# A change to a kernel

A Trainium2 kernel in Tile for eight cores. Each change is traced through the code before it is run; then its result is given, and at the end why.

## The reference

~~~python
import numpy as np
import jax
import jax.numpy as jnp
def _softmax(x, axis=-1):
    return jax.nn.softmax(x, axis=axis)
def _gelu(x):
    return jax.nn.gelu(x, approximate=True)
def _silu(x):
    return jax.nn.silu(x)
def _sigmoid(x):
    return jax.nn.sigmoid(x)
def _layernorm(x, axis=-1, eps=1e-05):
    m = jnp.mean(x, axis=axis, keepdims=True)
    v = jnp.var(x, axis=axis, keepdims=True)
    return (x - m) / jnp.sqrt(v + eps)
def _scatter_add(tgt, idx, src, axis=0):
    return tgt.at[idx].add(src)
def _segment_sum(src, seg, n):
    return jax.ops.segment_sum(src, seg, n)
kernel_name = 'mk_prb_d1_jaxref_r8_2b400a'
def setup_float32(seed: int=0):
    np.random.seed(seed)
    _w = jnp.asarray
    def _L0_attn_setup():
        import jax, jax.numpy as jnp
        import numpy as np
        B, S, D, H, F = (4, 1024, 128, 16, 64)
        DK = D // H
        EPS = 1e-06
        def _heads(x, W, b):
            y = jnp.einsum('bsd,de->bse', x, W) + b
            return y.reshape(x.shape[0], x.shape[1], H, DK).transpose(0, 2, 1, 3)
        key = jax.random.key(0)
        ks = jax.random.split(key, 6)
        scale = 1.0 / np.sqrt(D)
        x = jax.random.normal(ks[0], (B, S, D), dtype=jnp.float32)
        Wq = jax.random.normal(ks[1], (D, D), dtype=jnp.float32) * scale
        Wk = jax.random.normal(ks[2], (D, D), dtype=jnp.float32) * scale
        Wv = jax.random.normal(ks[3], (D, D), dtype=jnp.float32) * scale
        Wo = jax.random.normal(ks[4], (D, D), dtype=jnp.float32) * scale
        rw = jax.random.normal(ks[5], (H, DK, F), dtype=jnp.float32) / np.sqrt(DK)
        zb = jnp.zeros((D,), dtype=jnp.float32)
        return {'x': x, 'Wq': Wq, 'bq': zb, 'Wk': Wk, 'bk': zb, 'Wv': Wv, 'bv': zb, 'Wo': Wo, 'bo': zb, 'rw': rw}
    _L0_attn_in = _L0_attn_setup()
    def _L0_ffn_setup():
        import jax, jax.numpy as jnp
        import numpy as np
        E, H, I = (8, 128, 512)
        B, S = (4, 256)
        key = jax.random.key(0)
        k0, k1, k2, k3 = jax.random.split(key, 4)
        s = 0.02
        return {'hidden_states': jax.random.normal(k0, (B, S, H), dtype=jnp.float32), 'w1': jax.random.normal(k1, (E, H, I), dtype=jnp.float32) * s, 'b1': jnp.zeros((E, I), dtype=jnp.float32), 'w2': jax.random.normal(k2, (E, I, H), dtype=jnp.float32) * s, 'b2': jnp.zeros((E, H), dtype=jnp.float32), 'wr': jax.random.normal(k3, (H, E), dtype=jnp.float32) * s, 'br': jnp.zeros((E,), dtype=jnp.float32)}
    _L0_ffn_in = _L0_ffn_setup()
    _d = {'L0_attn_x': _L0_attn_in['x'], 'L0_attn_Wq': _L0_attn_in['Wq'], 'L0_attn_bq': _L0_attn_in['bq'], 'L0_attn_Wk': _L0_attn_in['Wk'], 'L0_attn_bk': _L0_attn_in['bk'], 'L0_attn_Wv': _L0_attn_in['Wv'], 'L0_attn_bv': _L0_attn_in['bv'], 'L0_attn_Wo': _L0_attn_in['Wo'], 'L0_attn_bo': _L0_attn_in['bo'], 'L0_attn_rw': _L0_attn_in['rw'], 'L0_ffn_w1': _L0_ffn_in['w1'], 'L0_ffn_b1': _L0_ffn_in['b1'], 'L0_ffn_w2': _L0_ffn_in['w2'], 'L0_ffn_b2': _L0_ffn_in['b2'], 'L0_ffn_wr': _L0_ffn_in['wr'], 'L0_ffn_br': _L0_ffn_in['br']}
    _x0 = _d['L0_attn_x']
    _d['L0_attn_x'] = jax.random.normal(jax.random.fold_in(jax.random.key(0), 1), (16, 256, 128), dtype=_x0.dtype)
    del _x0
    return _d
def reference_float32(L0_attn_x, L0_attn_Wq, L0_attn_bq, L0_attn_Wk, L0_attn_bk, L0_attn_Wv, L0_attn_bv, L0_attn_Wo, L0_attn_bo, L0_attn_rw, L0_ffn_w1, L0_ffn_b1, L0_ffn_w2, L0_ffn_b2, L0_ffn_wr, L0_ffn_br):
    def _L0_attn_ref(x, Wq, bq, Wk, bk, Wv, bv, Wo, bo, rw):
        import jax, jax.numpy as jnp
        import numpy as np
        B, S, D, H, F = (4, 1024, 128, 16, 64)
        DK = D // H
        EPS = 1e-06
        def _heads(x, W, b):
            y = jnp.einsum('bsd,de->bse', x, W) + b
            return y.reshape(x.shape[0], x.shape[1], H, DK).transpose(0, 2, 1, 3)
        q = _heads(x, Wq, bq)
        k = _heads(x, Wk, bk)
        v = _heads(x, Wv, bv)
        qp = jax.nn.relu(jnp.einsum('bhsd,hdf->bhsf', q, rw)) + EPS
        kp = jax.nn.relu(jnp.einsum('bhsd,hdf->bhsf', k, rw)) + EPS
        kv = jnp.einsum('bhsf,bhsd->bhfd', kp, v)
        qkv = jnp.einsum('bhsf,bhfd->bhsd', qp, kv)
        norm = jnp.einsum('bhsf,bhf->bhs', qp, kp.sum(axis=2))
        out = qkv / (norm[..., None] + EPS)
        out = out.transpose(0, 2, 1, 3).reshape(x.shape[0], x.shape[1], D)
        return jnp.einsum('bsd,de->bse', out, Wo) + bo
    def _L0_ffn_ref(hidden_states, w1, b1, w2, b2, wr, br):
        import jax, jax.numpy as jnp
        import numpy as np
        E, H, I = (8, 128, 512)
        B, S = (4, 256)
        b, s, h = hidden_states.shape
        x = hidden_states.reshape(-1, h)
        logits = x @ wr + br
        probs = jax.nn.softmax(logits, axis=-1)
        top_p, top_i = jax.lax.top_k(probs, 2)
        gate = top_p[:, 0] / (top_p[:, 0] + top_p[:, 1])
        top1 = top_i[:, 0]
        out = jnp.zeros_like(x)
        n_experts = w1.shape[0]
        for e in range(n_experts):
            hmid = jax.nn.gelu(x @ w1[e] + b1[e], approximate=False)
            hout = hmid @ w2[e] + b2[e]
            mask = top1 == e
            out = out + jnp.where(mask[:, None], hout * gate[:, None], 0.0)
        return out.reshape(b, s, h)
    x = L0_attn_x
    xn = _layernorm(x, axis=-1)
    x = x + _L0_attn_ref(xn, L0_attn_Wq, L0_attn_bq, L0_attn_Wk, L0_attn_bk, L0_attn_Wv, L0_attn_bv, L0_attn_Wo, L0_attn_bo, L0_attn_rw) + _L0_ffn_ref(xn, L0_ffn_w1, L0_ffn_b1, L0_ffn_w2, L0_ffn_b2, L0_ffn_wr, L0_ffn_br)
    return x
_drawn_inputs = setup_float32
def setup_float32(seed=0):
    import zlib
    import numpy as np
    out = dict(_drawn_inputs(seed))
    spreads = {'L0_attn_bq': (0.0, 0.8),
     'L0_attn_bk': (0.0, 0.8),
     'L0_attn_bv': (0.0, 0.1),
     'L0_attn_bo': (0.0, 0.1),
     'L0_ffn_b1': (0.0, 0.636),
     'L0_ffn_b2': (0.0, 0.1),
     'L0_ffn_br': (0.0, 0.1)}
    factors = {}
    for name, (base, spread) in spreads.items():
        noise = np.random.default_rng([zlib.crc32(name.encode()), seed]).standard_normal(out[name].shape)
        drawn = base * np.exp(spread * noise) if base else spread * noise
        out[name] = jnp.asarray(drawn.astype(out[name].dtype))
    for name, factor in factors.items():
        out[name] = (out[name] * factor).astype(out[name].dtype)
    return out
def setup_inputs():
    return {k: jnp.asarray(v).astype(jnp.bfloat16) for k, v in setup_float32(0).items()}
def reference(**inputs):
    out = reference_float32(**{k: v.astype(jnp.float32) for k, v in inputs.items()})
    return jax.tree.map(lambda v: v.astype(jnp.bfloat16), out)
~~~

## The kernel

This version passes the check below.

~~~python
import concourse.bass as bass
import concourse.tile as tile
from concourse import mybir
from concourse.libnrt import ArmIdentity, get_dma_mask_from_physical
F32 = mybir.dt.float32
F16 = mybir.dt.float16
BF = mybir.dt.bfloat16
I32 = mybir.dt.int32
U16 = mybir.dt.uint16
ACTF = mybir.ActivationFunctionType
OP = mybir.AluOpType
AX = mybir.AxisListType
PE, ACT, DVE = mybir.EngineType.PE, mybir.EngineType.Activation, mybir.EngineType.DVE
POOL, SP = mybir.EngineType.Pool, mybir.EngineType.SP
EPS = 1e-6
def input_shard_spec():
    return {"L0_attn_x": (("core_a", "core_b", "hbm"), None, None)}
def kernel(tc, ins, outs):
    nc = tc.nc
    x = ins["L0_attn_x"]
    out = outs[0]
    phys_of = {ArmIdentity(k, n=128).logical: ArmIdentity(k, n=128).pa for k in range(128)}
    with (
        tc.tile_pool(name="w", bufs=1) as wp,
        tc.tile_pool(name="ps", bufs=8, space=bass.MemoryType.PSUM) as pp,
    ):
        def sb(shape, dt, name):
            return wp.tile(shape, dt, name=name)
        def mm(shape=(128, 512), dt=F32, name="mm"):
            return pp.tile(list(shape), dt, name=name, tag="mm")
        order = tc.manual_schedule(engines={PE, ACT, DVE, POOL, SP})
        order.__enter__()
        xs = sb([128, 4, 128], BF, "xs")
        wr = sb([128, 8], BF, "wr")
        rwl = sb([128, 64], BF, "rwl")
        brb = sb([128, 8], BF, "brb")
        bqk = sb([128, 2], BF, "bqk")
        brow = sb([128, 256], BF, "brow")
        b1p = sb([128, 512], BF, "b1p")
        b2p = sb([128, 128], BF, "b2p")
        w1 = sb([128, 8, 512], BF, "w1")
        w2 = sb([128, 8, 512], BF, "w2")
        W = {k: sb([128, 128], BF, k) for k in ("Wk", "Wq", "Wv", "Wo")}
        def ldw(k):
            nc.sync.dma_start(out=W[k][:], in_=ins["L0_attn_" + k][:, :])
        nc.sync.dma_start(out=xs[:].rearrange("p (b j) d -> p b (j d)", b=2), in_=x.rearrange("b (p j) d -> p b (j d)", p=128))
        with nc.allow_non_contiguous_dma(reason="small"):
            nc.scalar.dma_start(out=wr[:], in_=ins["L0_ffn_wr"][:, :])
            nc.scalar.dma_start(out=brb[:], in_=ins["L0_ffn_br"].rearrange("(o d) -> o d", o=1).to_broadcast([128, 8]))
            ldw("Wk")
            nc.sync.dma_start(out=rwl[:], in_=ins["L0_attn_rw"].rearrange("h k f -> (h k) f"))
            nc.sync.dma_start(out=bqk[:, 1:2], in_=ins["L0_attn_bk"].rearrange("(p o) -> p o", o=1))
            ldw("Wq")
            ldw("Wv")
            nc.sync.dma_start(out=bqk[:, 0:1], in_=ins["L0_attn_bq"].rearrange("(p o) -> p o", o=1))
        for g in range(2):
            nc.sync.dma_start(out=w1[:, g * 4:g * 4 + 4, :], in_=ins["L0_ffn_w1"][g * 4:g * 4 + 4].rearrange("e k i -> k e i"))
        ldw("Wo")
        for g in range(2):
            nc.sync.dma_start(out=w2[:, g * 4:g * 4 + 4, :].rearrange("p e (c d) -> p e c d", c=4), in_=ins["L0_ffn_w2"][g * 4:g * 4 + 4].rearrange("e (p c) d -> p e c d", p=128))
        w1v = w1[:].rearrange("k e (p c) -> k e c p", c=4)
        w2v = w2[:].rearrange("p e (c d) -> p e c d", c=4)
        b1v = b1p[:].rearrange("k (p c) -> k c p", c=4)
        ones = sb([128, 512], BF, "ones")
        nc.vector.memset(ones[:], 1.0)
        epst = sb([128, 1], F32, "epst")
        nc.vector.memset(epst[:], 1e-5)
        ltp = sb([128, 4, 128], BF, "ltp")
        nc.vector.memset(ltp[:], 0.0)
        epsm = sb([128, 128], BF, "epsm")
        nc.vector.memset(epsm[:], EPS)
        vaug = sb([128, 4, 16, 9], BF, "vaug")
        nc.vector.memset(vaug[:].rearrange("p c h d -> p (c h) d")[:, :, 8:9], 1.0)
        nc.vector.memset(brow[:], 0.0)
        nc.vector.memset(b1p[:], 0.0)
        nc.vector.memset(b2p[:], 0.0)
        cm = sb([128, 128], BF, "cm")
        nc.gpsimd.memset(cm[:], -1.0 / 128)
        ident = sb([128, 128], BF, "ident")
        nc.gpsimd.memset(ident[:], 1.0)
        nc.gpsimd.affine_select(out=ident[:], in_=ident[:], pattern=[[-1, 128]], compare_op=OP.is_equal, fill=0.0, base=0, channel_multiplier=1)
        nc.gpsimd.affine_select(out=cm[:], in_=cm[:], pattern=[[-1, 128]], compare_op=OP.not_equal, fill=127.0 / 128, base=0, channel_multiplier=1)
        ec = sb([128, 9], F32, "ec")
        nc.gpsimd.iota(ec[:], pattern=[[1, 9]], base=0, channel_multiplier=0, allow_small_or_imprecise_dtypes=True)
        tri = sb([128, 128], BF, "tri")
        nc.gpsimd.memset(tri[:], 1.0)
        nc.gpsimd.affine_select(out=tri[:], in_=tri[:], pattern=[[1, 128]], compare_op=OP.is_gt, fill=0.0, base=0, channel_multiplier=-1)
        hm = sb([128, 16], BF, "hm")
        nc.gpsimd.memset(hm[:], 1.0)
        nc.gpsimd.affine_select(out=hm[:], in_=hm[:], pattern=[[-8, 16]], compare_op=OP.is_ge, fill=0.0, base=0, channel_multiplier=1)
        nc.gpsimd.affine_select(out=hm[:], in_=hm[:], pattern=[[8, 16]], compare_op=OP.is_ge, fill=0.0, base=7, channel_multiplier=-1)
        BD = sb([128, 16, 64], BF, "BD")
        nc.gpsimd.tensor_tensor(out=BD[:], in0=rwl[:].unsqueeze(1).to_broadcast([128, 16, 64]), in1=hm[:].unsqueeze(2).to_broadcast([128, 16, 64]), op=OP.mult)
        bd = BD[:].rearrange("p h f -> p (h f)")
        iot = sb([128, 512], F16, "iot")
        nc.gpsimd.iota(iot[:], pattern=[[1, 512]], base=0, channel_multiplier=0, allow_small_or_imprecise_dtypes=True)
        sel0 = sb([128, 128], BF, "sel0")
        nc.gpsimd.memset(sel0[:], 1.0)
        nc.gpsimd.affine_select(out=sel0[:], in_=sel0[:], pattern=[[0, 128]], compare_op=OP.is_equal, fill=0.0, base=0, channel_multiplier=1)
        nc.gpsimd.dma_start(out=brow[0:1, 0:128], in_=ins["L0_attn_bv"].rearrange("(o d) -> o d", o=1))
        for k in (0, 32):
            nc.gpsimd.dma_start(out=b1p[k:k + 8, :], in_=ins["L0_ffn_b1"][:, :])
        m2 = sb([128, 2], F32, "m2")
        nc.gpsimd.memset(m2[:], 1.0)
        nc.gpsimd.affine_select(out=m2[:, 0:1], in_=m2[:, 0:1], pattern=[[0, 1]], compare_op=OP.is_gt, fill=0.0, base=64, channel_multiplier=-1)
        nc.gpsimd.affine_select(out=m2[:, 1:2], in_=m2[:, 1:2], pattern=[[0, 1]], compare_op=OP.is_ge, fill=0.0, base=-64, channel_multiplier=1)
        nc.gpsimd.dma_start(out=brow[0:1, 128:256], in_=ins["L0_attn_bo"].rearrange("(o d) -> o d", o=1))
        for k in (0, 32):
            nc.gpsimd.dma_start(out=b2p[k:k + 8, :], in_=ins["L0_ffn_b2"][:, :])
        nc.gpsimd.tensor_scalar(out=b1p[32:64, :], in0=b1p[32:64, :], scalar1=-1.0, scalar2=None, op0=OP.mult)
        junk = mm()
        for i in range(24):
            nc.tensor.matmul(junk[:, 0:128], lhsT=ones[:, 0:128], rhs=ones[:, 0:128], start=True, stop=True)
        lp = mm((128, 5, 8))
        nc.tensor.matmul(lp[:, 4, :], lhsT=cm[:], rhs=wr[:], start=True, stop=True)
        wh = sb([128, 8], BF, "wh")
        wl = sb([128, 8], BF, "wl")
        nc.scalar.activation(out=wh[:], in_=lp[:, 4, :], func=ACTF.Copy)
        xTp = mm(dt=BF)
        for c in range(4):
            nc.tensor.transpose(xTp[:, c * 128:(c + 1) * 128], xs[:, c, :], ident[:])
        xT = sb([128, 512], BF, "xT")
        nc.scalar.activation(out=xT[:], in_=xTp[:], func=ACTF.Copy)
        st = sb([128, 4, 6], F32, "st")
        mv = sb([128, 4, 2], F32, "mv")
        for c in range(4):
            nc.vector.bn_stats(out=st[:, c, :], in_=xs[:, c, :])
        nc.vector.tensor_tensor(out=wl[:], in0=lp[:, 4, :], in1=wh[:], op=OP.subtract)
        for c in range(4):
            nc.vector.bn_aggr(out=mv[:, c, :], in_=st[:, c, :])
        rstd = sb([128, 4], F32, "rstd")
        nc.scalar.activation(out=rstd[:], in_=mv[:, :, 1], func=ACTF.Sqrt, bias=epst[:, 0:1])
        dum = sb([128, 1], F32, "dum")
        nc.scalar.activation(out=dum[:], in_=epst[:], func=ACTF.Gelu)
        nc.vector.reciprocal(out=rstd[:], in_=rstd[:])
        lq = mm((128, 4, 8))
        for c in range(4):
            nc.tensor.matmul(lq[:, c, :], lhsT=xT[:, c * 128:(c + 1) * 128], rhs=wh[:], start=True, stop=False)
            nc.tensor.matmul(lq[:, c, :], lhsT=xT[:, c * 128:(c + 1) * 128], rhs=wl[:], start=False, stop=True)
        xn = sb([128, 4, 128], BF, "xn")
        xnTp = mm(dt=BF)
        def norm(c):
            nc.vector.tensor_scalar(out=xn[:, c, :], in0=xs[:, c, :], scalar1=mv[:, c, 0:1], scalar2=rstd[:, c:c + 1], op0=OP.subtract, op1=OP.mult)
            nc.tensor.transpose(xnTp[:, c * 128:(c + 1) * 128], xn[:, c, :], ident[:])
        L = sb([128, 4, 8], F32, "L")
        norm(0)
        nc.vector.tensor_tensor(out=L[:], in0=lq[:], in1=rstd[:].unsqueeze(2).to_broadcast([128, 4, 8]), op=OP.mult)
        norm(1)
        nc.vector.tensor_tensor(out=L[:], in0=L[:], in1=brb[:].unsqueeze(1).to_broadcast([128, 4, 8]), op=OP.add)
        m8 = sb([128, 4, 8], F32, "m8")
        ix = sb([128, 4, 8], U16, "ix")
        norm(2)
        for c in range(4):
            nc.vector.max(out=m8[:, c, :], in_=L[:, c, :])
        norm(3)
        for c in range(4):
            nc.vector.max_index(out=ix[:, c, :], in_max=m8[:, c, :], in_values=L[:, c, :])
        M = sb([128, 4, 8], BF, "M")
        nc.vector.tensor_tensor(out=ltp[:, :, 0:8], in0=ix[:, :, 0:1].to_broadcast([128, 4, 8]), in1=ec[:, 0:8].unsqueeze(1).to_broadcast([128, 4, 8]), op=OP.is_lt)
        nc.vector.tensor_tensor(out=M[:], in0=ix[:, :, 0:1].to_broadcast([128, 4, 8]), in1=ec[:, 0:8].unsqueeze(1).to_broadcast([128, 4, 8]), op=OP.is_equal)
        nc.vector.tensor_tensor(out=ltp[:, :, 32:40], in0=ix[:, :, 0:1].to_broadcast([128, 4, 8]), in1=ec[:, 1:9].unsqueeze(1).to_broadcast([128, 4, 8]), op=OP.is_lt)
        xnT = sb([128, 512], BF, "xnT")
        nc.scalar.activation(out=xnT[:], in_=xnTp[:], func=ACTF.Copy)
        qT = sb([128, 512], BF, "qT")
        kT = sb([128, 512], BF, "kT")
        kp = sb([128, 4, 1024], BF, "kp")
        qp = sb([128, 8, 512], BF, "qp")
        kvb = sb([128, 2, 8, 2, 9], BF, "kvb")
        att = sb([128, 4, 16, 8], BF, "att")
        va = vaug[:].rearrange("p c h d -> p c (h d)")
        def proj(t, wn, i):
            p = mm()
            nc.tensor.matmul(p[:], lhsT=W[wn][:], rhs=xnT[:], start=True, stop=True)
            nc.scalar.activation(out=t[:], in_=p[:], func=ACTF.Identity, bias=bqk[:, i:i + 1])
        def vproj():
            p = mm()
            for c in range(4):
                nc.tensor.matmul(p[:, c * 128:(c + 1) * 128], lhsT=sel0[:], rhs=brow[:, 0:128], start=True, stop=False)
                nc.tensor.matmul(p[:, c * 128:(c + 1) * 128], lhsT=xnT[:, c * 128:(c + 1) * 128], rhs=W["Wv"][:], start=False, stop=True)
            nc.scalar.activation(out=vaug[:].rearrange("p c h d -> p (c h) d")[:, :, 0:8], in_=p[:].rearrange("p (g d) -> p g d", d=8), func=ACTF.Copy)
        def relu(o, i, act):
            if act:
                nc.scalar.activation(out=o, in_=i, func=ACTF.Relu)
            else:
                nc.vector.tensor_scalar_max(out=o, in0=i, scalar1=0.0)
        def kfeat(c, hf, act):
            p = mm()
            nc.tensor.matmul(p[:], lhsT=kT[:, c * 128:(c + 1) * 128], rhs=bd[:, hf * 512:(hf + 1) * 512], start=True, stop=True)
            relu(kp[:, c, hf * 512:(hf + 1) * 512], p[:], act)
        def qfeat(j, act):
            p = mm()
            nc.tensor.matmul(p[:], lhsT=bd[:, j * 128:(j + 1) * 128], rhs=qT[:], start=True, stop=True)
            relu(qp[:, j, :], p[:], act)
        def kvmat(b):
            kvp = mm((128, 144))
            for c in (2 * b, 2 * b + 1):
                nc.tensor.matmul(kvp[:], lhsT=epsm[:], rhs=va[:, c, :], start=(c == 2 * b), stop=False, skip_group_check=True)
            for c in (2 * b, 2 * b + 1):
                for j in range(8):
                    nc.tensor.matmul(kvp[:, j * 18:(j + 1) * 18], lhsT=kp[:, c, j * 128:(j + 1) * 128], rhs=va[:, c, j * 18:(j + 1) * 18], start=False, stop=(j == 7 and c == 2 * b + 1), skip_group_check=True)
            nc.vector.tensor_tensor(out=kvb[:, b], in0=kvp[:].rearrange("p (j t d) -> p j t d", t=2, d=9), in1=m2[:].unsqueeze(1).unsqueeze(3).to_broadcast([128, 8, 2, 9]), op=OP.mult)
        def qkv(b):
            kb = kvb[:, b].rearrange("p j t d -> p (j t d)")
            op_ = mm((128, 2, 144))
            for cc in range(2):
                c = 2 * b + cc
                nc.tensor.matmul(op_[:, cc, :], lhsT=epsm[:], rhs=kb, start=True, stop=False, skip_group_check=True)
                for j in range(8):
                    nc.tensor.matmul(op_[:, cc, j * 18:(j + 1) * 18], lhsT=qp[:, j, c * 128:(c + 1) * 128], rhs=kb[:, j * 18:(j + 1) * 18], start=False, stop=(j == 7), skip_group_check=True)
            o4 = op_[:].rearrange("p c (h d) -> p c h d", d=9)
            rn = sb([128, 2, 16], F32, f"rn{b}")
            nc.vector.tensor_scalar_add(out=rn[:], in0=o4[:, :, :, 8], scalar1=EPS)
            nc.vector.reciprocal(out=rn[:], in_=rn[:])
            nc.vector.tensor_tensor(out=att[:, 2 * b:2 * b + 2], in0=o4[:, :, :, 0:8], in1=rn[:].unsqueeze(3).to_broadcast([128, 2, 16, 8]), op=OP.mult)
        q = mm((128, 64))
        qv = q[:, 0:32].rearrange("p (c e) -> p c e", e=8)
        for c in range(4):
            nc.tensor.matmul(qv, lhsT=ones[:, 0:128], rhs=ltp[:, c, 0:8].unsqueeze(1).to_broadcast([128, 4, 8]), start=(c == 0), stop=False, skip_group_check=True)
        for c in range(3):
            nc.tensor.matmul(qv[:, c + 1:4, :], lhsT=ones[:, 0:128], rhs=M[:, c, :].unsqueeze(1).to_broadcast([128, 3 - c, 8]), start=False, stop=False, skip_group_check=True)
        nc.tensor.matmul(qv, lhsT=tri[:], rhs=M[:], start=False, stop=False, skip_group_check=True)
        for c in range(4):
            nc.tensor.matmul(q[:, 40:41], lhsT=ltp[:, c, :], rhs=ones[:, 0:1], start=False, stop=(c == 3), skip_group_check=True)
        proj(kT, "Wk", 1)
        proj(qT, "Wq", 0)
        mq = sb([128, 4, 8], F32, "mq")
        nc.vector.tensor_tensor(out=mq[:], in0=qv, in1=M[:], op=OP.mult)
        row = sb([1, 2, 9], F32, "row")
        nc.vector.memset(row[:, 0, 8:9], 512.0)
        nc.vector.memset(row[:, 1, 8:9], 0.0)
        nc.vector.tensor_copy(out=row[0:1, 0, 0:8], in_=q[0:1, 0:8])
        pos = sb([128, 4], F32, "pos")
        nc.vector.tensor_reduce(out=pos[:], in_=mq[:], axis=AX.X, op=OP.add)
        nc.vector.tensor_scalar(out=row[0:1, 1, 0:8], in0=q[0:1, 0:8], scalar1=-1.0, scalar2=512.0, op0=OP.mult, op1=OP.add)
        thr = sb([128, 1], F32, "thr")
        nc.vector.tensor_copy(out=thr[:], in_=q[:, 40:41])
        P = sb([128, 4, 512], BF, "P")
        for c in range(4):
            nc.vector.tensor_scalar(out=P[:, c, :], in0=iot[:], scalar1=pos[:, c:c + 1], scalar2=None, op0=OP.is_equal)
        nums = sb([1, 10], I32, "nums")
        z = sb([1, 2, 9], F32, "z")
        n2 = sb([1, 2], F32, "n2")
        nc.vector.tensor_scalar(out=z[:], in0=row[:], scalar1=0.0, scalar2=None, op0=OP.is_equal)
        nc.vector.tensor_scalar_max(out=nums[0:1, 0:3], in0=row[0:1, 0, 2:5], scalar1=1.0)
        nc.vector.tensor_scalar_max(out=nums[0:1, 3:6], in0=row[0:1, 1, 4:7], scalar1=1.0)
        nc.vector.tensor_reduce(out=n2[:], in_=z[:], axis=AX.X, op=OP.add)
        nc.vector.scalar_tensor_tensor(out=z[:], in0=z[:], scalar=1000.0, in1=row[:], op0=OP.mult, op1=OP.add)
        nc.vector.tensor_scalar(out=nums[0:1, 8:9], in0=n2[0:1, 0:1], scalar1=-1.0, scalar2=None, op0=OP.add)
        nc.vector.tensor_scalar(out=nums[0:1, 9:10], in0=n2[0:1, 1:2], scalar1=-1.0, scalar2=8.0, op0=OP.mult, op1=OP.add)
        nc.vector.tensor_reduce(out=nums[0:1, 6:8], in_=z[:], axis=AX.X, op=OP.min)
        oh = sb([128, 512], BF, "oh")
        nc.vector.tensor_scalar(out=oh[:], in0=iot[:], scalar1=thr[:, 0:1], scalar2=None, op0=OP.is_ge)
        vproj()
        kfeat(0, 0, True)
        kfeat(0, 1, True)
        kfeat(1, 0, True)
        kfeat(1, 1, True)
        xsp = mm()
        for c in range(4):
            nc.tensor.matmul(xsp[:], lhsT=xn[:, c, :], rhs=P[:, c, :], start=(c == 0), stop=(c == 3))
        xsT = sb([128, 512], BF, "xsT")
        nc.vector.tensor_copy(out=xsT[:, 0:256], in_=xsp[:, 0:256])
        nc.scalar.activation(out=xsT[:, 256:512], in_=xsp[:, 256:512], func=ACTF.Copy)
        why = "clamped to the window by the max and min above"
        _, fe = nc.values_load_multi_w_load_instructions(nums[0:1, 8:10], engines=[POOL], min_val=0, max_val=7, skip_runtime_bounds_check_because=why)
        wf1 = sb([128, 2, 512], BF, "wf1")
        wf2 = sb([128, 2, 512], BF, "wf2")
        for s in range(2):
            nc.gpsimd.tensor_copy(out=wf1[:, s, :], in_=w1[:, bass.ds(fe[s], 1), :].squeeze(1))
        for s in range(2):
            nc.gpsimd.tensor_copy(out=wf2[:, s, :], in_=w2[:, bass.ds(fe[s], 1), :].squeeze(1))
        nc.gpsimd.tensor_scalar(out=b2p[32:64, :], in0=b2p[32:64, :], scalar1=-1.0, scalar2=None, op0=OP.mult)
        wf1v = wf1[:].rearrange("k e (p c) -> k e c p", c=4)
        wf2v = wf2[:].rearrange("p e (c d) -> p e c d", c=4)
        g = sb([128, 4], F32, "g")
        nc.vector.tensor_tensor(out=g[:], in0=m8[:, :, 0], in1=m8[:, :, 1], op=OP.subtract)
        nc.scalar.activation(out=g[:], in_=g[:], func=ACTF.Tanh, scale=0.5)
        nc.vector.tensor_scalar(out=g[:], in0=g[:], scalar1=0.5, scalar2=0.5, op0=OP.mult, op1=OP.add)
        kfeat(2, 0, True)
        kfeat(2, 1, False)
        kfeat(3, 0, True)
        kfeat(3, 1, False)
        _, nv = nc.values_load_multi_w_load_instructions(nums[0:1, 0:8], engines=[PE], min_val=1, max_val=512, skip_runtime_bounds_check_because=why)
        regs = [nc.tensor.shape_register(i) for i in range(8)]
        passes = [(3, 2, 0), (2, 1, 0), (1, 0, 0), (4, 3, 1), (5, 4, 1), (6, 5, 1), ("f", 6, 0), ("f", 7, 1)]
        sides = [0, 0, 0, 1, 1, 1, 0, 1]
        for k in (0, 4):
            nc.tensor.move_shape(regs[k:k + 4], [[(-1 if sides[i] else 1, nv[i])] for i in range(k, k + 4)])
        def win(a, i, side):
            return (a[:, ::-1] if side else a).shape_from_register(regs[i])
        PT = sb([128, 4, 512], BF, "PT")
        def ptrans(s, act):
            tp = mm(dt=BF)
            for c in range(4):
                nc.tensor.transpose(tp[:, c * 128:(c + 1) * 128], P[:, c, s * 128:(s + 1) * 128], ident[:])
            if act:
                nc.scalar.activation(out=PT[:, s, :], in_=tp[:], func=ACTF.Copy)
            else:
                nc.vector.tensor_copy(out=PT[:, s, :], in_=tp[:])
        h = sb([128, 4, 512], BF, "h")
        def up(c):
            p = mm()
            for (e, i, side) in passes:
                lw = wf1v[:, side, c, :] if e == "f" else w1v[:, e, c, :]
                nc.tensor.matmul(win(p[:], i, side), lhsT=lw, rhs=win(xsT[:], i, side), start=True, stop=False, skip_group_check=True)
                nc.tensor.matmul(win(p[:], i, side), lhsT=b1v[:, c, :], rhs=win(oh[:], i, side), start=False, stop=True, skip_group_check=True)
            nc.scalar.activation(out=h[:, c, :], in_=p[:], func=ACTF.Gelu)
        ptrans(0, False)
        ptrans(1, True)
        kvmat(0)
        kvmat(1)
        qfeat(0, False)
        qfeat(1, True)
        up(0)
        qfeat(2, False)
        qfeat(3, True)
        up(1)
        qfeat(4, False)
        qfeat(5, False)
        up(2)
        qfeat(6, False)
        qfeat(7, False)
        up(3)
        ptrans(2, False)
        ptrans(3, True)
        qkv(0)
        qkv(1)
        yp = mm()
        for (e, i, side) in passes:
            for c in range(4):
                lw = wf2v[:, side, c, :] if e == "f" else w2v[:, e, c, :]
                nc.tensor.matmul(win(yp[:], i, side), lhsT=lw, rhs=win(h[:, c, :], i, side), start=(c == 0), stop=(c == 3), skip_group_check=True)
        attT = sb([128, 512], BF, "attT")
        atp = mm(dt=BF)
        for c in range(4):
            nc.tensor.transpose(atp[:, c * 128:(c + 1) * 128], att[:, c].rearrange("p h d -> p (h d)"), ident[:])
        nc.scalar.activation(out=attT[:], in_=atp[:], func=ACTF.Copy)
        yT = sb([128, 512], BF, "yT")
        nc.vector.tensor_copy(out=yT[:, 0:256], in_=yp[:, 0:256])
        nc.scalar.activation(out=yT[:, 256:512], in_=yp[:, 256:512], func=ACTF.Copy)
        acc = mm()
        nc.tensor.matmul(acc[:], lhsT=ident[:], rhs=xs[:].rearrange("p c d -> p (c d)"), start=True, stop=False, skip_group_check=True)
        for c in range(4):
            nc.tensor.matmul(acc[:, c * 128:(c + 1) * 128], lhsT=sel0[:], rhs=brow[:, 128:256], start=False, stop=False, skip_group_check=True)
            nc.tensor.matmul(acc[:, c * 128:(c + 1) * 128], lhsT=attT[:, c * 128:(c + 1) * 128], rhs=W["Wo"][:], start=False, stop=(c == 3), skip_group_check=True)
        ys = sb([128, 4, 128], BF, "ys")
        ysp = [mm((128, 256)) for _ in range(2)]
        for s in range(4):
            o = ysp[s // 2][:, (s % 2) * 128:(s % 2) * 128 + 128]
            nc.tensor.matmul(o, lhsT=oh[:, s * 128:(s + 1) * 128], rhs=b2p[:], start=True, stop=False, skip_group_check=True)
            nc.tensor.matmul(o, lhsT=yT[:, s * 128:(s + 1) * 128], rhs=ident[:], start=False, stop=True, skip_group_check=True)
        nc.vector.tensor_copy(out=ys[:, 0:2, :].rearrange("p c d -> p (c d)"), in_=ysp[0][:])
        nc.scalar.activation(out=ys[:, 2:4, :].rearrange("p c d -> p (c d)"), in_=ysp[1][:], func=ACTF.Copy)
        res = sb([128, 4, 128], F32, "res")
        nc.scalar.activation(out=res[:].rearrange("p c d -> p (c d)"), in_=acc[:], func=ACTF.Copy)
        fin = sb([128, 4, 128], BF, "fin")
        ob = [mm((128, 256)) for _ in range(2)]
        for c in range(4):
            o = ob[c // 2][:, (c % 2) * 128:(c % 2) * 128 + 128]
            for s in range(4):
                nc.tensor.matmul(o, lhsT=PT[:, s, c * 128:(c + 1) * 128], rhs=ys[:, s, :], start=(s == 0), stop=(s == 3))
            if c % 2:
                for d in (c - 1, c):
                    nc.vector.scalar_tensor_tensor(out=fin[:, d, :], in0=ob[c // 2][:, (d % 2) * 128:(d % 2) * 128 + 128], scalar=g[:, d:d + 1], in1=res[:, d, :], op0=OP.mult, op1=OP.add)
        order.__exit__(None, None, None)
        gath = sb([128, 8, 512], BF, "gath")
        f2 = fin[:].rearrange("p c d -> p (c d)")
        ov = out.rearrange("(r b) (p j) d -> p r b (j d)", b=2, p=128)
        gv = gath[:].rearrange("p r (b e) -> p r b e", b=2)
        with tc.collective(replica_groups=[list(range(8))], shared_outs=[gath[:]], sems=1) as cc:
            for arm in tc.SwitchCoreId([POOL, SP], n=128):
                r = arm.logical % 8
                dst = phys_of[arm.logical - r]
                if r:
                    mask = get_dma_mask_from_physical(arm.pa.phys, dst.phys)
                    cc.remote_dma(gath[:, r, :], f2, remote_sem=cc.sems[0], pid=dst.pnc, routing_id=dst.rid, dma_engine_mask=mask)
                else:
                    inc = sum(bin(get_dma_mask_from_physical(phys_of[arm.logical + k].phys, arm.pa.phys)).count("1") for k in range(1, 8))
                    nc.sync.dma_start(out=ov[:, 0], in_=fin[:].rearrange("p (b j) d -> p b (j d)", b=2))
                    cc.wait_entry_barrier(synchronizes=[gath[:]])
                    cc.wait_inc(cc.sems[0], inc, acquire=[gath[:]])
                    for k in range(1, 8):
                        nc.sync.dma_start(out=ov[:, k], in_=gv[:, k])
~~~

## The check

Each version is built for the chip and then run in the instruction-level simulator with its race detector on. The run must end, and the outputs must be finite and agree with the reference within bounds. A version can fail by a data race, a semaphore race, a deadlock, NaN or inf, wrong values, a read of memory that it has not written, or a refusal by the build. The simulator fills memory that was never written with NaN and refuses most reads of bytes that still belong to an earlier tile. Tile gives a tile its slot at its first write; tiles of one tag take their slots in the order in which the code first writes them, while other ready work may be reordered; a deadlock over slots is found when the kernel is built. The race detector takes semaphore waits and drains, with what follows from them, as order. Queue order serves between TensorE's matmuls and transposes, except in the row-tile case below; on another engine it does not order a compute instruction's write after an earlier compute instruction's read, whatever the distance. It also counts as data races, when nothing orders them, two engines on one PSUM bank and 32-partition quadrant, reads included; two matmuls from different row tiles of one tiling mode into one bank and quadrant; and two Pool instructions in which different Q7 cores both read or both write the same 16 partitions, the cores being counted from each operand's start partition. A wait on an engine's compute instruction covers its earlier compute instructions. Most reads of SBUF or PSUM bytes last written under another tensor's name are refused, padding included.

## Change 1, to the kernel above

~~~diff
--- before.py
+++ after.py
@@ -35,7 +35,8 @@
         rwl = sb([128, 64], BF, "rwl")
         brb = sb([128, 8], BF, "brb")
         bqk = sb([128, 2], BF, "bqk")
-        brow = sb([128, 256], BF, "brow")
+        bvb = sb([128, 128], BF, "bvb")
+        bob = sb([128, 128], BF, "bob")
         b1p = sb([128, 512], BF, "b1p")
         b2p = sb([128, 128], BF, "b2p")
         w1 = sb([128, 8, 512], BF, "w1")
@@ -44,34 +45,41 @@
         def ldw(k):
             nc.sync.dma_start(out=W[k][:], in_=ins["L0_attn_" + k][:, :])
         nc.sync.dma_start(out=xs[:].rearrange("p (b j) d -> p b (j d)", b=2), in_=x.rearrange("b (p j) d -> p b (j d)", p=128))
-        with nc.allow_non_contiguous_dma(reason="small"):
+        def bcast(k, n):
+            return ins[k].rearrange("(o d) -> o d", o=1).to_broadcast([128, n])
+        with nc.allow_non_contiguous_dma(reason="bias columns"):
             nc.scalar.dma_start(out=wr[:], in_=ins["L0_ffn_wr"][:, :])
-            nc.scalar.dma_start(out=brb[:], in_=ins["L0_ffn_br"].rearrange("(o d) -> o d", o=1).to_broadcast([128, 8]))
             ldw("Wk")
+            nc.scalar.dma_start(out=brb[:], in_=bcast("L0_ffn_br", 8))
             nc.sync.dma_start(out=rwl[:], in_=ins["L0_attn_rw"].rearrange("h k f -> (h k) f"))
-            nc.sync.dma_start(out=bqk[:, 1:2], in_=ins["L0_attn_bk"].rearrange("(p o) -> p o", o=1))
+            nc.scalar.dma_start(out=bqk[:, 1:2], in_=ins["L0_attn_bk"].rearrange("(p o) -> p o", o=1))
             ldw("Wq")
+            nc.scalar.dma_start(out=bqk[:, 0:1], in_=ins["L0_attn_bq"].rearrange("(p o) -> p o", o=1))
             ldw("Wv")
-            nc.sync.dma_start(out=bqk[:, 0:1], in_=ins["L0_attn_bq"].rearrange("(p o) -> p o", o=1))
+        nc.sync.dma_start(out=b1p[0:8, :], in_=ins["L0_ffn_b1"][:, :])
         for g in range(2):
             nc.sync.dma_start(out=w1[:, g * 4:g * 4 + 4, :], in_=ins["L0_ffn_w1"][g * 4:g * 4 + 4].rearrange("e k i -> k e i"))
+        nc.sync.dma_start(out=bvb[:], in_=bcast("L0_attn_bv", 128))
+        nc.sync.dma_start(out=bob[:], in_=bcast("L0_attn_bo", 128))
         ldw("Wo")
+        nc.sync.dma_start(out=b2p[0:8, :], in_=ins["L0_ffn_b2"][:, :])
         for g in range(2):
             nc.sync.dma_start(out=w2[:, g * 4:g * 4 + 4, :].rearrange("p e (c d) -> p e c d", c=4), in_=ins["L0_ffn_w2"][g * 4:g * 4 + 4].rearrange("e (p c) d -> p e c d", p=128))
         w1v = w1[:].rearrange("k e (p c) -> k e c p", c=4)
         w2v = w2[:].rearrange("p e (c d) -> p e c d", c=4)
         b1v = b1p[:].rearrange("k (p c) -> k c p", c=4)
-        ones = sb([128, 512], BF, "ones")
+        ones = sb([128, 128], BF, "ones")
         nc.vector.memset(ones[:], 1.0)
         epst = sb([128, 1], F32, "epst")
         nc.vector.memset(epst[:], 1e-5)
+        dum = sb([128, 2], F32, "dum")
+        nc.scalar.activation(out=dum[:, 0:1], in_=epst[:], func=ACTF.Sqrt)
         ltp = sb([128, 4, 128], BF, "ltp")
         nc.vector.memset(ltp[:], 0.0)
         epsm = sb([128, 128], BF, "epsm")
         nc.vector.memset(epsm[:], EPS)
         vaug = sb([128, 4, 16, 9], BF, "vaug")
         nc.vector.memset(vaug[:].rearrange("p c h d -> p (c h) d")[:, :, 8:9], 1.0)
-        nc.vector.memset(brow[:], 0.0)
         nc.vector.memset(b1p[:], 0.0)
         nc.vector.memset(b2p[:], 0.0)
         cm = sb([128, 128], BF, "cm")
@@ -89,28 +97,26 @@
         nc.gpsimd.memset(hm[:], 1.0)
         nc.gpsimd.affine_select(out=hm[:], in_=hm[:], pattern=[[-8, 16]], compare_op=OP.is_ge, fill=0.0, base=0, channel_multiplier=1)
         nc.gpsimd.affine_select(out=hm[:], in_=hm[:], pattern=[[8, 16]], compare_op=OP.is_ge, fill=0.0, base=7, channel_multiplier=-1)
-        BD = sb([128, 16, 64], BF, "BD")
-        nc.gpsimd.tensor_tensor(out=BD[:], in0=rwl[:].unsqueeze(1).to_broadcast([128, 16, 64]), in1=hm[:].unsqueeze(2).to_broadcast([128, 16, 64]), op=OP.mult)
+        h4 = sb([128, 4], BF, "h4")
+        nc.gpsimd.tensor_tensor(out=h4[:], in0=hm[:, 0:4], in1=hm[:, 4:8], op=OP.add)
+        nc.gpsimd.tensor_tensor(out=h4[:], in0=h4[:], in1=hm[:, 8:12], op=OP.add)
+        nc.gpsimd.tensor_tensor(out=h4[:], in0=h4[:], in1=hm[:, 12:16], op=OP.add)
+        BD = sb([128, 4, 64], BF, "BD")
+        nc.gpsimd.tensor_tensor(out=BD[:], in0=rwl[:].unsqueeze(1).to_broadcast([128, 4, 64]), in1=h4[:].unsqueeze(2).to_broadcast([128, 4, 64]), op=OP.mult)
         bd = BD[:].rearrange("p h f -> p (h f)")
         iot = sb([128, 512], F16, "iot")
         nc.gpsimd.iota(iot[:], pattern=[[1, 512]], base=0, channel_multiplier=0, allow_small_or_imprecise_dtypes=True)
-        sel0 = sb([128, 128], BF, "sel0")
-        nc.gpsimd.memset(sel0[:], 1.0)
-        nc.gpsimd.affine_select(out=sel0[:], in_=sel0[:], pattern=[[0, 128]], compare_op=OP.is_equal, fill=0.0, base=0, channel_multiplier=1)
-        nc.gpsimd.dma_start(out=brow[0:1, 0:128], in_=ins["L0_attn_bv"].rearrange("(o d) -> o d", o=1))
-        for k in (0, 32):
-            nc.gpsimd.dma_start(out=b1p[k:k + 8, :], in_=ins["L0_ffn_b1"][:, :])
         m2 = sb([128, 2], F32, "m2")
         nc.gpsimd.memset(m2[:], 1.0)
         nc.gpsimd.affine_select(out=m2[:, 0:1], in_=m2[:, 0:1], pattern=[[0, 1]], compare_op=OP.is_gt, fill=0.0, base=64, channel_multiplier=-1)
         nc.gpsimd.affine_select(out=m2[:, 1:2], in_=m2[:, 1:2], pattern=[[0, 1]], compare_op=OP.is_ge, fill=0.0, base=-64, channel_multiplier=1)
-        nc.gpsimd.dma_start(out=brow[0:1, 128:256], in_=ins["L0_attn_bo"].rearrange("(o d) -> o d", o=1))
-        for k in (0, 32):
-            nc.gpsimd.dma_start(out=b2p[k:k + 8, :], in_=ins["L0_ffn_b2"][:, :])
-        nc.gpsimd.tensor_scalar(out=b1p[32:64, :], in0=b1p[32:64, :], scalar1=-1.0, scalar2=None, op0=OP.mult)
+        xb = sb([128, 4, 128], F32, "xb")
+        nc.gpsimd.tensor_tensor(out=xb[:], in0=xs[:], in1=bob[:].unsqueeze(1).to_broadcast([128, 4, 128]), op=OP.add)
         junk = mm()
-        for i in range(24):
-            nc.tensor.matmul(junk[:, 0:128], lhsT=ones[:, 0:128], rhs=ones[:, 0:128], start=True, stop=True)
+        def warm(n):
+            for _ in range(n):
+                nc.tensor.matmul(junk[:, 0:128], lhsT=ones[:], rhs=ones[:], start=True, stop=True)
+        warm(17)
         lp = mm((128, 5, 8))
         nc.tensor.matmul(lp[:, 4, :], lhsT=cm[:], rhs=wr[:], start=True, stop=True)
         wh = sb([128, 8], BF, "wh")
@@ -119,6 +125,7 @@
         xTp = mm(dt=BF)
         for c in range(4):
             nc.tensor.transpose(xTp[:, c * 128:(c + 1) * 128], xs[:, c, :], ident[:])
+        warm(5)
         xT = sb([128, 512], BF, "xT")
         nc.scalar.activation(out=xT[:], in_=xTp[:], func=ACTF.Copy)
         st = sb([128, 4, 6], F32, "st")
@@ -130,13 +137,13 @@
             nc.vector.bn_aggr(out=mv[:, c, :], in_=st[:, c, :])
         rstd = sb([128, 4], F32, "rstd")
         nc.scalar.activation(out=rstd[:], in_=mv[:, :, 1], func=ACTF.Sqrt, bias=epst[:, 0:1])
-        dum = sb([128, 1], F32, "dum")
-        nc.scalar.activation(out=dum[:], in_=epst[:], func=ACTF.Gelu)
+        nc.scalar.activation(out=dum[:, 1:2], in_=epst[:], func=ACTF.Gelu)
         nc.vector.reciprocal(out=rstd[:], in_=rstd[:])
         lq = mm((128, 4, 8))
         for c in range(4):
             nc.tensor.matmul(lq[:, c, :], lhsT=xT[:, c * 128:(c + 1) * 128], rhs=wh[:], start=True, stop=False)
             nc.tensor.matmul(lq[:, c, :], lhsT=xT[:, c * 128:(c + 1) * 128], rhs=wl[:], start=False, stop=True)
+        warm(8)
         xn = sb([128, 4, 128], BF, "xn")
         xnTp = mm(dt=BF)
         def norm(c):
@@ -175,22 +182,22 @@
         def vproj():
             p = mm()
             for c in range(4):
-                nc.tensor.matmul(p[:, c * 128:(c + 1) * 128], lhsT=sel0[:], rhs=brow[:, 0:128], start=True, stop=False)
-                nc.tensor.matmul(p[:, c * 128:(c + 1) * 128], lhsT=xnT[:, c * 128:(c + 1) * 128], rhs=W["Wv"][:], start=False, stop=True)
-            nc.scalar.activation(out=vaug[:].rearrange("p c h d -> p (c h) d")[:, :, 0:8], in_=p[:].rearrange("p (g d) -> p g d", d=8), func=ACTF.Copy)
-        def relu(o, i, act):
-            if act:
-                nc.scalar.activation(out=o, in_=i, func=ACTF.Relu)
-            else:
-                nc.vector.tensor_scalar_max(out=o, in0=i, scalar1=0.0)
-        def kfeat(c, hf, act):
-            p = mm()
-            nc.tensor.matmul(p[:], lhsT=kT[:, c * 128:(c + 1) * 128], rhs=bd[:, hf * 512:(hf + 1) * 512], start=True, stop=True)
-            relu(kp[:, c, hf * 512:(hf + 1) * 512], p[:], act)
-        def qfeat(j, act):
-            p = mm()
-            nc.tensor.matmul(p[:], lhsT=bd[:, j * 128:(j + 1) * 128], rhs=qT[:], start=True, stop=True)
-            relu(qp[:, j, :], p[:], act)
+                nc.tensor.matmul(p[:, c * 128:(c + 1) * 128], lhsT=xnT[:, c * 128:(c + 1) * 128], rhs=W["Wv"][:], start=True, stop=True)
+            nc.vector.tensor_tensor(out=vaug[:, :, :, 0:8], in0=p[:].rearrange("p (c h d) -> p c h d", c=4, d=8), in1=bvb[:].rearrange("p (h d) -> p h d", d=8).unsqueeze(1).to_broadcast([128, 4, 16, 8]), op=OP.add)
+        def kfeat(b):
+            ps = [mm((128, 2, 256)) for _ in range(4)]
+            for c in range(2):
+                for r in range(4):
+                    t = (2 * b + c) * 128
+                    nc.tensor.matmul(ps[r][:, c, :], lhsT=kT[32 * r:32 * r + 32, t:t + 128], rhs=bd[32 * r:32 * r + 32, :], start=True, stop=True, skip_group_check=True)
+            for r in range(4):
+                nc.scalar.activation(out=kp[:, 2 * b:2 * b + 2, r * 256:(r + 1) * 256], in_=ps[r][:], func=ACTF.Relu)
+        def qfeat(k):
+            ps = [mm() for _ in range(4)]
+            for r in range(4):
+                nc.tensor.matmul(ps[r][:], lhsT=bd[32 * r:32 * r + 32, k * 128:(k + 1) * 128], rhs=qT[32 * r:32 * r + 32, :], start=True, stop=True)
+            for r in range(4):
+                nc.vector.tensor_scalar(out=qp[:, 2 * r + k, :], in0=ps[r][:], scalar1=0.0, scalar2=EPS, op0=OP.max, op1=OP.add)
         def kvmat(b):
             kvp = mm((128, 144))
             for c in (2 * b, 2 * b + 1):
@@ -204,9 +211,8 @@
             op_ = mm((128, 2, 144))
             for cc in range(2):
                 c = 2 * b + cc
-                nc.tensor.matmul(op_[:, cc, :], lhsT=epsm[:], rhs=kb, start=True, stop=False, skip_group_check=True)
                 for j in range(8):
-                    nc.tensor.matmul(op_[:, cc, j * 18:(j + 1) * 18], lhsT=qp[:, j, c * 128:(c + 1) * 128], rhs=kb[:, j * 18:(j + 1) * 18], start=False, stop=(j == 7), skip_group_check=True)
+                    nc.tensor.matmul(op_[:, cc, j * 18:(j + 1) * 18], lhsT=qp[:, j, c * 128:(c + 1) * 128], rhs=kb[:, j * 18:(j + 1) * 18], start=True, stop=True, skip_group_check=True)
             o4 = op_[:].rearrange("p c (h d) -> p c h d", d=9)
             rn = sb([128, 2, 16], F32, f"rn{b}")
             nc.vector.tensor_scalar_add(out=rn[:], in0=o4[:, :, :, 8], scalar1=EPS)
@@ -223,6 +229,7 @@
             nc.tensor.matmul(q[:, 40:41], lhsT=ltp[:, c, :], rhs=ones[:, 0:1], start=False, stop=(c == 3), skip_group_check=True)
         proj(kT, "Wk", 1)
         proj(qT, "Wq", 0)
+        kfeat(0)
         mq = sb([128, 4, 8], F32, "mq")
         nc.vector.tensor_tensor(out=mq[:], in0=qv, in1=M[:], op=OP.mult)
         row = sb([1, 2, 9], F32, "row")
@@ -250,11 +257,7 @@
         nc.vector.tensor_reduce(out=nums[0:1, 6:8], in_=z[:], axis=AX.X, op=OP.min)
         oh = sb([128, 512], BF, "oh")
         nc.vector.tensor_scalar(out=oh[:], in0=iot[:], scalar1=thr[:, 0:1], scalar2=None, op0=OP.is_ge)
-        vproj()
-        kfeat(0, 0, True)
-        kfeat(0, 1, True)
-        kfeat(1, 0, True)
-        kfeat(1, 1, True)
+        nc.vector.tensor_scalar(out=b1p[32:40, :], in0=b1p[0:8, :], scalar1=-1.0, scalar2=None, op0=OP.mult)
         xsp = mm()
         for c in range(4):
             nc.tensor.matmul(xsp[:], lhsT=xn[:, c, :], rhs=P[:, c, :], start=(c == 0), stop=(c == 3))
@@ -269,17 +272,14 @@
             nc.gpsimd.tensor_copy(out=wf1[:, s, :], in_=w1[:, bass.ds(fe[s], 1), :].squeeze(1))
         for s in range(2):
             nc.gpsimd.tensor_copy(out=wf2[:, s, :], in_=w2[:, bass.ds(fe[s], 1), :].squeeze(1))
-        nc.gpsimd.tensor_scalar(out=b2p[32:64, :], in0=b2p[32:64, :], scalar1=-1.0, scalar2=None, op0=OP.mult)
         wf1v = wf1[:].rearrange("k e (p c) -> k e c p", c=4)
         wf2v = wf2[:].rearrange("p e (c d) -> p e c d", c=4)
         g = sb([128, 4], F32, "g")
         nc.vector.tensor_tensor(out=g[:], in0=m8[:, :, 0], in1=m8[:, :, 1], op=OP.subtract)
         nc.scalar.activation(out=g[:], in_=g[:], func=ACTF.Tanh, scale=0.5)
         nc.vector.tensor_scalar(out=g[:], in0=g[:], scalar1=0.5, scalar2=0.5, op0=OP.mult, op1=OP.add)
-        kfeat(2, 0, True)
-        kfeat(2, 1, False)
-        kfeat(3, 0, True)
-        kfeat(3, 1, False)
+        kfeat(1)
+        vproj()
         _, nv = nc.values_load_multi_w_load_instructions(nums[0:1, 0:8], engines=[PE], min_val=1, max_val=512, skip_runtime_bounds_check_because=why)
         regs = [nc.tensor.shape_register(i) for i in range(8)]
         passes = [(3, 2, 0), (2, 1, 0), (1, 0, 0), (4, 3, 1), (5, 4, 1), (6, 5, 1), ("f", 6, 0), ("f", 7, 1)]
@@ -305,22 +305,17 @@
                 nc.tensor.matmul(win(p[:], i, side), lhsT=lw, rhs=win(xsT[:], i, side), start=True, stop=False, skip_group_check=True)
                 nc.tensor.matmul(win(p[:], i, side), lhsT=b1v[:, c, :], rhs=win(oh[:], i, side), start=False, stop=True, skip_group_check=True)
             nc.scalar.activation(out=h[:, c, :], in_=p[:], func=ACTF.Gelu)
+        up(0)
         ptrans(0, False)
+        qfeat(0)
+        up(1)
         ptrans(1, True)
+        qfeat(1)
+        up(2)
         kvmat(0)
         kvmat(1)
-        qfeat(0, False)
-        qfeat(1, True)
-        up(0)
-        qfeat(2, False)
-        qfeat(3, True)
-        up(1)
-        qfeat(4, False)
-        qfeat(5, False)
-        up(2)
-        qfeat(6, False)
-        qfeat(7, False)
         up(3)
+        nc.vector.tensor_scalar(out=b2p[32:40, :], in0=b2p[0:8, :], scalar1=-1.0, scalar2=None, op0=OP.mult)
         ptrans(2, False)
         ptrans(3, True)
         qkv(0)
@@ -339,10 +334,8 @@
         nc.vector.tensor_copy(out=yT[:, 0:256], in_=yp[:, 0:256])
         nc.scalar.activation(out=yT[:, 256:512], in_=yp[:, 256:512], func=ACTF.Copy)
         acc = mm()
-        nc.tensor.matmul(acc[:], lhsT=ident[:], rhs=xs[:].rearrange("p c d -> p (c d)"), start=True, stop=False, skip_group_check=True)
-        for c in range(4):
-            nc.tensor.matmul(acc[:, c * 128:(c + 1) * 128], lhsT=sel0[:], rhs=brow[:, 128:256], start=False, stop=False, skip_group_check=True)
-            nc.tensor.matmul(acc[:, c * 128:(c + 1) * 128], lhsT=attT[:, c * 128:(c + 1) * 128], rhs=W["Wo"][:], start=False, stop=(c == 3), skip_group_check=True)
+        for c in range(4):
+            nc.tensor.matmul(acc[:, c * 128:(c + 1) * 128], lhsT=attT[:, c * 128:(c + 1) * 128], rhs=W["Wo"][:], start=True, stop=True)
         ys = sb([128, 4, 128], BF, "ys")
         ysp = [mm((128, 256)) for _ in range(2)]
         for s in range(4):
@@ -352,7 +345,7 @@
         nc.vector.tensor_copy(out=ys[:, 0:2, :].rearrange("p c d -> p (c d)"), in_=ysp[0][:])
         nc.scalar.activation(out=ys[:, 2:4, :].rearrange("p c d -> p (c d)"), in_=ysp[1][:], func=ACTF.Copy)
         res = sb([128, 4, 128], F32, "res")
-        nc.scalar.activation(out=res[:].rearrange("p c d -> p (c d)"), in_=acc[:], func=ACTF.Copy)
+        nc.vector.tensor_tensor(out=res[:].rearrange("p c d -> p (c d)"), in0=acc[:], in1=xb[:].rearrange("p c d -> p (c d)"), op=OP.add)
         fin = sb([128, 4, 128], BF, "fin")
         ob = [mm((128, 256)) for _ in range(2)]
         for c in range(4):
@@ -367,17 +360,19 @@
         f2 = fin[:].rearrange("p c d -> p (c d)")
         ov = out.rearrange("(r b) (p j) d -> p r b (j d)", b=2, p=128)
         gv = gath[:].rearrange("p r (b e) -> p r b e", b=2)
-        with tc.collective(replica_groups=[list(range(8))], shared_outs=[gath[:]], sems=1) as cc:
+        with tc.collective(replica_groups=[list(range(8))], shared_outs=[gath[:]], sems=2) as cc:
             for arm in tc.SwitchCoreId([POOL, SP], n=128):
                 r = arm.logical % 8
                 dst = phys_of[arm.logical - r]
+                def lanes(k):
+                    return get_dma_mask_from_physical(phys_of[arm.logical - r + k].phys, dst.phys)
                 if r:
-                    mask = get_dma_mask_from_physical(arm.pa.phys, dst.phys)
-                    cc.remote_dma(gath[:, r, :], f2, remote_sem=cc.sems[0], pid=dst.pnc, routing_id=dst.rid, dma_engine_mask=mask)
+                    cc.remote_dma(gath[:, r, :], f2, remote_sem=cc.sems[r // 4], pid=dst.pnc, routing_id=dst.rid, dma_engine_mask=lanes(r))
                 else:
-                    inc = sum(bin(get_dma_mask_from_physical(phys_of[arm.logical + k].phys, arm.pa.phys)).count("1") for k in range(1, 8))
                     nc.sync.dma_start(out=ov[:, 0], in_=fin[:].rearrange("p (b j) d -> p b (j d)", b=2))
                     cc.wait_entry_barrier(synchronizes=[gath[:]])
-                    cc.wait_inc(cc.sems[0], inc, acquire=[gath[:]])
-                    for k in range(1, 8):
-                        nc.sync.dma_start(out=ov[:, k], in_=gv[:, k])
+                    for half in range(2):
+                        ks = range(max(1, 4 * half), 4 * half + 4)
+                        cc.wait_inc(cc.sems[half], sum(bin(lanes(k)).count("1") for k in ks), acquire=[gath[:, ks[0]:ks[-1] + 1, :]])
+                        for k in ks:
+                            nc.sync.dma_start(out=ov[:, k], in_=gv[:, k])
~~~

### Trace

1. The diff, hunk by hunk.
- Tiles: `brow` becomes `bvb` and `bob`, each [128,128] BF.
- Loads: `bqk` and `brb` move to or within the scalar queue. `b1p[0:8]` and `b2p[0:8]` are now loaded by `nc.sync.dma_start` inside the early load block. `bvb` and `bob` are broadcast loads.
- Constants: `ones` shrinks to 128 columns, `dum` becomes [128,2] with an early Sqrt, and the `brow` memset goes.
- Pool: `h4` is added, `BD` shrinks to [128,4,64], `xb` is added; `sel0`, the Pool bias loads and the Pool negations go.
- PE warmup: `warm(17)`, `warm(5)` and `warm(8)` all write `junk`.
- `vproj`, `kfeat` and `qfeat` are rewritten; the last two use 32-row operands and four "mm" tiles each.
- `qkv` loses its `epsm` matmul. The order of calls changes.
- Negations of `b1p[32:40]` and `b2p[32:40]` are now on DVE.
- `acc` loses the residual and bias matmuls; `res` adds `xb`.
- Collective: `sems=2`, with two waits.

2. `BD` and `kfeat`. `h4[:, i]` sums `hm` columns i, 4+i, 8+i and 12+i, so for partition p it is 1 where head(p) mod 4 = i. Rows 32r to 32r+31 hold heads 4r to 4r+3.
- `ps[r][:, c, :]` is 256 columns, head 4r+i at i*64, copied to `kp[..., r*256:(r+1)*256]`, which is (4r+i)*64 overall. For r=0, 1 and 3 the starts are 0, 256 and 768. The layout agrees with `kvmat`, where j covers heads 2j and 2j+1.
- `qfeat(k)`: `bd[..., k*128:(k+1)*128]` holds heads 4r+2k and 4r+2k+1, so j = 2r+k, matching `qp[:, 2 * r + k, :]`. k=0 and k=1 fill all eight j.
- `op0=OP.max, op1=OP.add` with EPS replaces the `epsm` matmul: adding EPS to every feature of `qp` contributes the same EPS times the column sum of `kb`. It agrees with the reference.

3. Do row tiles share a bank? In `kfeat`, row tile r writes only `ps[r]`, and each "mm" tile is padded to one bank. Both c values for a given r come from the same row tile, and each matmul is a whole group with `start=True, stop=True`, so clearing the bits of the bank loses nothing. Reuse of a bank by another row tile follows an ACT or DVE read of the old tile. The Trainium skill's TensorE page allows operands starting at 0, 32, 64 and 96, with distinct output banks per row tile; lhsT and rhs start on the same partition here. `junk` has no reader, but its matmuls use all 128 rows, another tiling mode, so a `kfeat` tile in its old bank follows by PE order.

4. Slots of "mm", bufs=8, by first write: `junk`, `lp`, `xTp`, `lq`, `xnTp`, `q`, proj K, proj Q fill eight. `kfeat(0)` then needs four more. `junk` ends at `warm(8)`; `lp` ends at the `wl` subtraction; `xTp` at the `xT` copy; `lq` at the first `L` product. All stand earlier in the code. `xsp` can take `xnTp`'s slot after the `xnT` copy. `kfeat(1)` takes four: `q`'s last read is `thr`, the proj reads are earlier, and `kfeat(0)`'s ReLUs are earlier. In the middle, `qfeat(0)` takes four after `up(0)` and a `ptrans`, all with readers already issued. At the end, `acc`, two `ysp` and two `ob` make five. No engine is asked to wait for something behind its own queue position, so no cycle appears.

5. Biases, attention side. `bvb` is loaded on sync before `vproj` reads it. Its view [128,16,8] unsqueezed to [128,4,16,8] matches `p` as c, h, d. One PSUM input and one SBUF input on DVE is legal. `bob` is loaded before `xb` is computed on Pool from `xs` and `bob`, both SBUF. `xb` is F32 [128,4,128] and joins `acc` in `res`, giving x + bo + attention. That closes.

6. FFN biases: who writes `b1p` and in what order? In code order:
- `nc.sync.dma_start(out=b1p[0:8, :], in_=ins["L0_ffn_b1"][:, :])`, ahead of the w1 loop.
- `nc.sync.dma_start(out=b2p[0:8, :], in_=ins["L0_ffn_b2"][:, :])`, ahead of the w2 loop.
- then, after `vaug`'s memset, the unchanged lines `nc.vector.memset(b1p[:], 0.0)` and `nc.vector.memset(b2p[:], 0.0)`.

In the old version the bias loads were issued by `nc.gpsimd.dma_start`, after these memsets. Now they precede them. Does anything make the load land last? The tracked dependency is write after write in code order: the memset covers all 128 partitions, rows 0 to 7 included, so it waits for the load and then overwrites it with zeros. No later DMA writes either tile; the Pool loads were deleted.

7. What follows. `nc.vector.tensor_scalar(out=b1p[32:40, :], in0=b1p[0:8, :], scalar1=-1.0, ...)` yields minus zero, and the same holds for `b2p[32:40]`. For `up(0)`, the matmul with `lhsT=b1v[:, c, :]` adds zero to every column; likewise c=1, 2 and 3. The `ysp` matmul with `rhs=b2p[:]` adds zero too. All bytes are written, so there is no NaN and no unwritten read.

Size: `setup_float32` draws b1 with spread 0.636, while `x @ w1` has a deviation of about 0.02·√128 ≈ 0.23. Without b1 the hidden value changes by roughly 0.4 per unit; through w2 that is about 0.02·√512·0.4 ≈ 0.18 per output, with b2's 0.1 on top, scaled by a gate between 0.5 and 1. Against outputs of order 1 that is an error near 0.1, far above bf16 rounding. The exact bound is not printed.

8. Could the memset ordering make a hang instead? The sync queue's `b1p` and `b2p` loads are first writes and wait on nothing from DVE; DVE merely stalls until they land. No cycle.

9. DVE negation from partition 0 to 32: eight partitions, single SBUF input, starts on quadrant boundaries. Rows 40 to 127 of `b1p` stay zero, so `oh` being 1 there is harmless. `ones` is read only as whole [128,128] or column 0, within its new size. `dum` columns are disjoint.

10. Collective. Senders r=1..3 increment `cc.sems[0]`, r=4..7 `cc.sems[1]`, by `r // 4`. The root's `ks` are 1..3 and 4..7, and each wait sums the lane counts of exactly those senders, so only the full sum meets it. The acquired slices `gath[:, 1:4]` and `gath[:, 4:8]` cover each following store. `gath[:, 0]` is not read. `tc.collective`'s handling of partial acquires is not printed.

11. Weighing. The row-tiled matmuls and the two-semaphore gather hold up on the printed lines. The certain fault, on every schedule, is that the retained memsets erase the b1 and b2 rows loaded before them. Forecast: the build and run finish with finite outputs that miss both FFN biases, and the comparison fails.

Verdict before the run: it gives wrong values (chance of passing: 4 in 100).

### Result

The version gave wrong values.

~~~text
AssertionError: relative error 1.027789e-01 > 2e-2
assert 0.10277887700993522 < 0.02
~~~

## Why change 1 failed

Another version passed the same check. Against the failing version:

~~~diff
--- before.py
+++ after.py
@@ -39,6 +39,10 @@
         bob = sb([128, 128], BF, "bob")
         b1p = sb([128, 512], BF, "b1p")
         b2p = sb([128, 128], BF, "b2p")
+        ones = sb([128, 128], BF, "ones")
+        nc.vector.memset(ones[:], 1.0)
+        nc.vector.memset(b1p[:], 0.0)
+        nc.vector.memset(b2p[:], 0.0)
         w1 = sb([128, 8, 512], BF, "w1")
         w2 = sb([128, 8, 512], BF, "w2")
         W = {k: sb([128, 128], BF, k) for k in ("Wk", "Wq", "Wv", "Wo")}
@@ -68,8 +72,6 @@
         w1v = w1[:].rearrange("k e (p c) -> k e c p", c=4)
         w2v = w2[:].rearrange("p e (c d) -> p e c d", c=4)
         b1v = b1p[:].rearrange("k (p c) -> k c p", c=4)
-        ones = sb([128, 128], BF, "ones")
-        nc.vector.memset(ones[:], 1.0)
         epst = sb([128, 1], F32, "epst")
         nc.vector.memset(epst[:], 1e-5)
         dum = sb([128, 2], F32, "dum")
@@ -80,8 +82,6 @@
         nc.vector.memset(epsm[:], EPS)
         vaug = sb([128, 4, 16, 9], BF, "vaug")
         nc.vector.memset(vaug[:].rearrange("p c h d -> p (c h) d")[:, :, 8:9], 1.0)
-        nc.vector.memset(b1p[:], 0.0)
-        nc.vector.memset(b2p[:], 0.0)
         cm = sb([128, 128], BF, "cm")
         nc.gpsimd.memset(cm[:], -1.0 / 128)
         ident = sb([128, 128], BF, "ident")
~~~

The change moves the bias loads from the Pool queue, where they followed the clears, to the sync queue ahead of them: `nc.sync.dma_start(out=b1p[0:8, :], ...)` and `nc.sync.dma_start(out=b2p[0:8, :], ...)`. The lines `nc.vector.memset(b1p[:], 0.0)` and `nc.vector.memset(b2p[:], 0.0)` stay where they were, now after the loads. Tile tracks write after write, so each memset waits for its load and then zeroes all 128 partitions, rows 0 to 7 included. The negations into rows 32 to 39 then copy zeros. Every `b1v` matmul in `up` and every `rhs=b2p[:]` matmul adds zero, so the FFN loses b1 and b2. All bytes are written, so nothing is NaN; the relative error is 0.1028 against 0.02. The message gives only the size; the cause comes from the code, and the repair confirms it.

In the first kernel the same memsets were harmless because the `nc.gpsimd.dma_start` loads came after them in code order.

The repair's first hunk puts both memsets before the loads, and its third deletes the late ones. That is a cure: the loads now land last. Moving `ones` has no part in it.

The rule is Tile's dependency tracking by code order. A chip would be harmed too: the same ordered instructions erase the biases there (not run).

The trace in hindsight. The forecast was right, by the true cause. Step 6 decided it, listing the load and the later memset in code order and finding that the memset "then overwrites it with zeros"; step 7 carried it to the zero matmuls. Step 7's estimate of "an error near 0.1", set against outputs of order 1, was rough; the run gives a relative error of 0.1028, and the bound that the step called unprinted is 0.02. Step 10 rested on unseen code, "`tc.collective`'s handling of partial acquires is not printed"; the passing version leaves that collective and the row-tiled matmuls unchanged, so the check accepts both, which settles nothing about a chip.

To carry over. When a load into part of a tile moves to another queue or place in the code, check where the clear of the whole tile stands: under Tile the later write in code order wins, and a clear left behind the load erases it without a NaN or a race.
